# A change to a kernel

A Trainium2 kernel in raw Bass. Each change is traced through the code before it is run; then its result is given, and at the end why.

## The inputs

From the reference program:

~~~python
kernel_name = 'mk_adaln_d1_jaxref_r4_20a058'
_drawn_inputs = setup_inputs
def setup_inputs(seed: int=0):
    np.random.seed(seed)
    _w = jnp.asarray
    def _L0_attn_setup():
        import jax, jax.numpy as jnp
        import numpy as np
        EPS = 1e-06
        key = jax.random.key(seed)
        ks = jax.random.split(key, 8)
        B, S, D = (4, 512, 256)
        sc = 1.0 / np.sqrt(D)
        return {'x_seq': jax.random.normal(ks[0], (B, S, D), jnp.float32), 'Wq': jax.random.normal(ks[1], (D, D), jnp.float32) * sc, 'bq': jax.random.normal(ks[2], (D,), jnp.float32) * 0.01, 'Wk': jax.random.normal(ks[3], (D, D), jnp.float32) * sc, 'bk': jax.random.normal(ks[4], (D,), jnp.float32) * 0.01, 'Wv': jax.random.normal(ks[5], (D, D), jnp.float32) * sc, 'bv': jax.random.normal(ks[6], (D,), jnp.float32) * 0.01, 'gamma': jnp.float32(0.9)}
    _L0_attn_in = _L0_attn_setup()
    def _L0_ffn_setup():
        import jax, jax.numpy as jnp
        import numpy as np
        D_MODEL, D_FF, N_EXP = (256, 1024, 8)
        key = jax.random.key(seed)
        ks = jax.random.split(key, 8)
        s = lambda fan_in: 1.0 / np.sqrt(fan_in)
        x = jax.random.normal(ks[0], (4, 512, D_MODEL), dtype=jnp.float32)
        Wr = jax.random.uniform(ks[1], (N_EXP, D_MODEL), jnp.float32, -s(D_MODEL), s(D_MODEL))
        br = jax.random.uniform(ks[2], (N_EXP,), jnp.float32, -s(D_MODEL), s(D_MODEL))
        W1 = jax.random.uniform(ks[3], (N_EXP, D_FF, D_MODEL), jnp.float32, -s(D_MODEL), s(D_MODEL))
        b1 = jax.random.uniform(ks[4], (N_EXP, D_FF), jnp.float32, -s(D_MODEL), s(D_MODEL))
        W2 = jax.random.uniform(ks[5], (N_EXP, D_MODEL, D_FF), jnp.float32, -s(D_FF), s(D_FF))
        b2 = jax.random.uniform(ks[6], (N_EXP, D_MODEL), jnp.float32, -s(D_FF), s(D_FF))
        return {'x': x, 'Wr': Wr, 'br': br, 'W1': W1, 'b1': b1, 'W2': W2, 'b2': b2}
    _L0_ffn_in = _L0_ffn_setup()
    _L0_c = _w((lambda *s: np.random.randn(*s).astype(np.float32) * 0.05)(2, 256))
    _L0_wmod = _w((lambda *s: np.random.randn(*s).astype(np.float32) * 0.05)(256, 6 * 256) * 256 ** (-0.5))
    _d = {'L0_attn_x_seq': _L0_attn_in['x_seq'], 'L0_attn_Wq': _L0_attn_in['Wq'], 'L0_attn_bq': _L0_attn_in['bq'], 'L0_attn_Wk': _L0_attn_in['Wk'], 'L0_attn_bk': _L0_attn_in['bk'], 'L0_attn_Wv': _L0_attn_in['Wv'], 'L0_attn_bv': _L0_attn_in['bv'], 'L0_attn_gamma': _L0_attn_in['gamma'], 'L0_ffn_Wr': _L0_ffn_in['Wr'], 'L0_ffn_br': _L0_ffn_in['br'], 'L0_ffn_W1': _L0_ffn_in['W1'], 'L0_ffn_b1': _L0_ffn_in['b1'], 'L0_ffn_W2': _L0_ffn_in['W2'], 'L0_ffn_b2': _L0_ffn_in['b2'], 'L0_c': _L0_c, 'L0_wmod': _L0_wmod}
    _x0 = _d['L0_attn_x_seq']
    _d['L0_attn_x_seq'] = jax.random.normal(jax.random.fold_in(jax.random.key(seed), 1), (2, 2048, 256), dtype=_x0.dtype)
    del _x0
    return _d
def setup_inputs(seed=0):
    import zlib
    import numpy as np
    out = dict(_drawn_inputs(seed))
    spreads = {}
    factors = {'L0_attn_Wq': 5.674,
     'L0_attn_bq': 8.0,
     'L0_attn_Wk': 4.985,
     'L0_attn_bk': 8.0,
     'L0_attn_bv': 8.0,
     'L0_ffn_br': 3.467,
     'L0_ffn_b1': 8.0,
     'L0_ffn_b2': 8.0}
    for name, (base, spread) in spreads.items():
        noise = np.random.default_rng([zlib.crc32(name.encode()), seed]).standard_normal(out[name].shape)
        drawn = base * np.exp(spread * noise) if base else spread * noise
        out[name] = jnp.asarray(drawn.astype(out[name].dtype))
    for name, factor in factors.items():
        out[name] = (out[name] * factor).astype(out[name].dtype)
    return out
~~~

## The kernel

This version passes the check below. Parts that the changes do not touch are left out, as marked.

~~~python
from contextlib import ExitStack
import numpy as np
import concourse.bass as bass
from concourse import mybir
F32 = mybir.dt.float32
F16 = mybir.dt.float16
I32 = mybir.dt.int32
ALU = mybir.AluOpType
ACT = mybir.ActivationFunctionType
AX_X, AX_XY = mybir.AxisListType.X, mybir.AxisListType.XY
P = 128
B, S, D = 2, 2048, 256
DK = D // P
NE, F = 8, 1024
FK = F // P
NTOK = B * S
NCH = NTOK // P
NT = NCH + NE - 1
# ... lines 19 to 28 left out
for _name, _n in (("ident", P), ("before", P), ("ones", P), ("slot_no", P), ("tile_no", NT), ("weight8", NE),
# ... lines 30 to 43 left out
def constants():
# ... lines 45 to 53 left out
    put("tile_no", np.arange(NT)[None, :])
# ... lines 55 to 59 left out
def need(eng, sem, count):
    if isinstance(count, int) and count <= 0:
        return
    eng.wait_ge(sem, count)
# ... lines 64 to 83 left out
AHEAD = 2
# ... lines 85 to 91 left out
def build(nc, x, wqkv, wv_rows, bqkv, gamma, wr, brb, w_raw, b1, b2b, c_t, wmod, consts, out):
    rows = nc.dram_tensor("token_rows", [NTOK, 2 * D], F32, kind="Internal").ap()
    with ExitStack() as ctx:
        def sb(name, shape, dt=F32):
            return ctx.enter_context(nc.sbuf_tensor(name, shape, dt))
        def sem(name):
            return ctx.enter_context(nc.semaphore(name))
        bank = {n: ctx.enter_context(nc.psum_tensor(f"ps_{n}", [P, 512], F32))
                for n in ("o0", "o1", "qk", "va", "x", "k")}
# ... lines 101 to 116 left out
        b1_sb = sb("b1_sb", [P, NE, FK])
        b2_sb = sb("b2_sb", [P, NE, D])
# ... lines 119 to 126 left out
        slot_token = sb("slot_token", [P, NT], I32)
        slot_late = sb("slot_late", [P, NT])
        slot_early = sb("slot_early", [P, NT])
        tile_matrix = sb("tile_matrix", [P, NT], I32)
# ... lines 131 to 163 left out
        tok = cut(8, 2 * D)
        hid = cut(FK, P)
        done_rows = cut(4, D)
        gate_now = cut(4, D)
        gate_part = cut(2, D)
        tok_s = cut(4, DK * P)
        hid_s = cut(2, FK * P)
        consts_now = cut(8, FK + 2)
        assert at[0] <= 11360
        tile_consts = sb("tile_consts", [P, NE, FK + 2])
        tok_parts = tok_s.bitcast(F16).rearrange("p r (i k t) -> p r i k t", i=2, k=DK)
        hid_parts = hid_s.bitcast(F16).rearrange("p r (i f t) -> p r i f t", i=2, f=FK)
# ... lines 176 to 206 left out
        den_eps, head_bits = scales[:, 12:13], scales[:, 13:14]
        scale_qk = sb("scale_qk", [P, DK, B])
        squares = gate_b.bitcast(F16)
        c16 = sb("c16", [P, 3 * P + NT + NCH], F16)
        code16 = c16[:, 3 * P + NT:3 * P + NT + NCH]
        before_less_all16, ones16 = c16[:, 0:P], c16[:, P:2 * P]
        slot_no16, tile_no16 = c16[:, 2 * P:3 * P], c16[:, 3 * P:3 * P + NT]
        def con(name):
            a, b = COLS[name]
            return cst[:, a:b]
        ident = con("ident")
        s_const, s_x = sem("constants_landed"), [sem(f"x_landed_{b}") for b in range(4)]
        s_cmod = [sem(f"wmod_part_landed_{i}") for i in range(3)]
        s_gamma, s_wqkv, s_misc, s_b2 = (sem("gamma_landed"), sem("wqkv_landed"), sem("biases_landed"),
                                         sem("b2_landed"))
        s_floor = sem("w_floors_ready")
        s_filler = sem("filler_cleared")
        s_hot, s_minus, s_numbers, s_distance, s_act_bits, s_tokens = map(sem, (
            "tiles_hot", "minus_slot_ready", "token_numbers_ready", "slot_distance_ready",
            "last_slots_hot", "slot_tokens_ready"))
        s_wr = sem("wr_landed")
        s_qkm, s_qks, s_ss, s_wvm, s_wvs, s_sv, s_whq, s_whv, s_hhs, s_decayed = map(sem, (
            "qk_bound_lane", "qk_bound_all", "qk_scale_ready", "v_bound_lane", "v_bound_all", "v_scale_ready",
            "qk_weights_hi", "v_weights_hi", "h_hi_ready", "decay_scaled"))
        s_late, s_bias_v = sem("late_setup_done"), sem("bias_v_ready")
        s_gat, s_vb, s_rows, s_rows_sb, s_gbt, s_gbrow, s_gb_sb = map(sem, (
            "gate_a_ready", "v_bias_gated", "mod_rows_done", "mod_rows_ready", "gate_b_ready", "gate_b_rows_done",
            "gate_b_rows_ready"))
        s_wraw, s_c = sem("w_raw_landed"), sem("c_landed")
        s_piece = sem("w_sums_cleared")
# ... lines 237 to 242 stand in the diff
            "b1_max_lane", "x_scale_step", "x_scale_ready",
            "consts16_ready", "hid_hi_ready", "hid_lo_ready", "tok_hi_ready", "tok_lo_ready"))
        s_tx = sem("tokens_transposed")
        s_cexp, s_csilu, s_modt, s_modt_ready = (sem("c_exp_ready"), sem("c_silu_ready"), sem("mod_t_done"),
                                                 sem("mod_t_ready"))
        s_garow, s_u, s_usum, s_gu, s_wvx, s_wvb, s_wqk = map(sem, (
            "gate_a_rows_done", "router_scaled", "router_sums_done", "router_gated",
            "router_through_v_done", "v_weights_ready", "qk_weights_ready"))
        s_bqkp, s_bqk, s_vbias, s_setup_read, s_wvr = map(sem, (
            "qk_bias_done", "qk_bias_ready", "v_bias_done", "setup_banks_read", "wv_rows_landed"))
        s_xe = sem("x_routed_ready")
        s_setup = sem("setup_step")
        s_pow = sem("power_step")
        s_marks = sem("marks")
        s_decay, s_init = sem("decay_ready"), sem("state_cleared")
        (s_st1, s_mv1, s_rs1s, s_rs1, s_xn1, s_xt, s_ht) = map(sem, (
            "stats1", "mean_var1", "rstd1_step", "rstd1", "xn1_ready", "x_transposed", "h_t_ready"))
        (s_qkp, s_vp, s_q, s_k, s_qg, s_v) = map(sem, (
            "qk_projected", "v_projected", "q_ready", "k_ready", "qg_ready", "v_ready"))
        (s_kx, s_kg, s_sc, s_att) = map(sem, ("k_transposed", "kg_ready", "scores_done", "att_ready"))
        (s_o, s_kv, s_state, s_den, s_rden, s_x1) = map(sem, (
            "attended_done", "kv_done", "state_ready", "den_ready", "rden_ready", "x1_ready"))
        (s_st2, s_mv2, s_rs2s, s_rs2, s_xn2, s_h2s, s_h2) = map(sem, (
            "stats2", "mean_var2", "rstd2_step", "rstd2", "xn2_ready", "h2_step", "h2_ready"))
        s_lgr = sem("logits_ready")
        s_sx = [sem(f"x1_stored_{b}") for b in range(B)]
        s_sh = [sem(f"h2_stored_{b}") for b in range(B)]
        s_route, s_chosen, s_rank, s_bits, s_ids, s_routed = map(sem, (
            "route_step", "chosen_ready", "ranks_done", "slots_hot", "ids_done", "routed"))
        s_in = [sem(f"tokens_gathered_{r}") for r in range(8)]
        s_out = [sem(f"rows_scattered_{r}") for r in range(4)]
        (s_idx, s_prep, s_hp, s_ha, s_hd, s_hx, s_hta, s_htd, s_y, s_ys, s_done) = map(sem, (
            "tokens_cleared", "tile_constants_step",
            "hidden_done", "hidden_ready_act", "hidden_ready_dve", "hidden_transposed", "hid_t_ready_act",
            "hid_t_ready_dve", "y_done", "y_step", "rows_done"))
        scratch = arena[:, 8 * 2 * D:11360]
        chosen16 = sb("chosen16", [P, NCH * NE], F16)[:]
        within = sb("within_expert", [P, NE * NCH], F16)
        pick = sb("pick", [P, NCH * (NE + 2)])
        top, best = pick[:, 0:NCH], pick[:, NCH:2 * NCH]
        hot = pick[:, 2 * NCH:NCH * (NE + 2)].rearrange("p (n e) -> p n e", e=NE)
        chosen_ne = chosen16.rearrange("p (e n) -> p n e", e=NE)
        minus_slot = scratch[:, 3392 + NCH * NT // 2:3392 + NCH * NT // 2 + NCH]
        distance = scratch[:, 6144:7168].bitcast(F16).rearrange("p (n s) -> p n s", s=P)
        in_tile = scratch[:, 2112:2112 + NCH * NT // 2].bitcast(F16).rearrange("p (n t) -> p n t", t=NT)
        in_slot = scratch[:, 4096:4096 + NCH * P // 2].bitcast(F16).rearrange("p (n s) -> p n s", s=P)
        block = ctx.enter_context(nc.Block())
        def att_item(k, u, lag):
            return item(k, u, lag, B, NCH)
        def ffn_item(k, u, lag):
            return item(k, u, lag, FFN[0], NT)
        def alone(eng, *waits):
            for w, c in waits:
                need(eng, w, c)
                eng.sem_inc(s_marks, 1)
        def matrix_at(k, lag):
            m = k - lag
            return m if not isinstance(m, int) or 0 <= m < NM else None
        def squared(m):
            return m + 1 + (HALVES - 1) * max(m + 1 - LANDS, 0)
        def landing(m):
            return (m + STAGES - 1 - (NM - 1) % STAGES) % STAGES + NM + 1 - STAGES
        def piece(v, i):
            return v[:, i * (MW // PIECES):(i + 1) * (MW // PIECES)]
        def raw_piece(m, i):
# ... lines 308 to 313 stand in the diff
            alone(eng, (s_wraw, 16 * m), (s_wlo, m - STAGES + 1))
            eng.dma_start(raw_w[:, bass.ds(landing(m), 1), :].rearrange("p a c -> p (a c)"),
                          w_raw[bass.ds(m, 1)].rearrange("a p c -> p (a c)")).then_inc(s_wraw, 16)
        def token_row(g, r):
            return r * S + g * P
        @block.sync
        def _(sp):
            sp.dma_start(c_sb, c_t).then_inc(s_c, 16)
            def slot(k, u):
                if it := att_item(k, u, LOAD):
                    n, g, r = it
                    alone(sp, (s_x[n % 4], n // 4 * 16), (s_x1, n - 7))
                    sp.dma_start(x_sb[:, r, g % 4, 0:D],
                                 x[bass.ds(token_row(g, r), P), :]).then_inc(s_x[n % 4], 16)
                    if n == 1:
                        sp.dma_start(cst[:], consts).then_inc(s_const, 16)
                        sp.dma_start(wqkv_sb, wqkv).then_inc(s_wqkv, 16)
                        sp.dma_start(bqkv_sb[:], bqkv).then_inc(s_wqkv, 16)
                        sp.dma_start(wr_sb[:], wr).then_inc(s_wr, 16)
                    if n == 3:
                        sp.dma_start(br_sb[:], brb).then_inc(s_misc, 16)
                        sp.dma_start(b1_sb[:], b1).then_inc(s_misc, 16)
                        sp.dma_start(wv_rows_sb, wv_rows).then_inc(s_wvr, 16)
                if (k, u) in FIRST_LOADS:
                    if k < 0:
                        sp.wait_ge(s_wqkv, 32)
                    load_matrix(sp, FIRST_LOADS.index((k, u)))
                if u == 0 and STAGES - 1 <= k < NM - 1:
                    load_matrix(sp, k + 1)
                if it := att_item(k, u, ATTEND):
                    n, g, r = it
                    alone(sp, (s_sx[r], g * 16), (s_x1, n + 1))
                    sp.dma_start(rows[bass.ds(token_row(g, r), P), 0:D], x1_sb[:, r, g % 2, 0:D]).then_inc(s_sx[r], 16)
                if isinstance(k, int) and (k, u) == (1, 0):
                    sp.dma_start(b2_sb[:], b2b).then_inc(s_b2, 16)
                if it := att_item(k, u, NORM2):
                    n, g, r = it
                    alone(sp, (s_sh[r], g * 16), (s_h2, n + 1))
                    sp.dma_start(rows[bass.ds(token_row(g, r), P), D:2 * D], h2[:, r, :]).then_inc(s_sh[r], 16)
            slots(sp, *ATT, slot)
        @block.gpsimd
        def _(pool):
# ... lines 356 to 358 left out
            def inverse_deviations(j, s_mv, mv, rs, s_step, s_ready):
                q = j % 2
                pool.wait_ge(s_mv, 2 * j + 2)
                pool.tensor_tensor(rs[:, q, :, 0], mv[:, q, :, 1], fixed[:, 1:2].to_broadcast([P, B]),
                                   ALU.add).then_inc(s_step, 1)
# ... lines 364 to 371 left out
            for i, value in enumerate((-0.5, LN_EPS)):
                pool.memset(fixed[:, i:i + 1], value).then_inc(s_init, 1)
            pool.wait_ge(s_init, INIT)
            def slot(k, u):
# ... lines 376 to 383 left out
                if it := att_item(k, u, NORM2):
# ... lines 385 to 393 left out
                    pool.tensor_tensor(h2[:, r, :], xn2[:, r, :], shift_b[:, r, :], ALU.add).then_inc(s_h2, 1)
# ... lines 395 to 412 left out
            pool.tensor_tensor(in_tile[:, by_act:NCH, :], in_tile[:, by_act:NCH, :],
                               code16[:, by_act:NCH].unsqueeze(2).to_broadcast([P, ACT_CHUNKS, NT]),
                               ALU.mult).then_inc(s_numbers, 1)
            pool.wait_ge(s_wscale, NM)
            of_scale = w_scale[:].rearrange("p (e a) -> p e a", a=2)
            of_unscale = w_unscale[:].rearrange("p (e a) -> p e a", a=2)
            pool.tensor_tensor(tile_consts[:, :, 0:FK], b1_sb[:], of_scale[:, :, 1:2].to_broadcast([P, NE, FK]),
                               ALU.mult).then_inc(s_prep, 1)
            pool.tensor_tensor(tile_consts[:, :, FK:FK + 1], of_unscale[:, :, 0:1], of_unscale[:, :, 1:2],
                               ALU.mult).then_inc(s_prep, 1)
            pool.memset(tile_consts[:, :, FK + 1:FK + 2], 0.0).then_inc(s_prep, 1)
            pool.wait_ge(s_prep, 3)
            pool.tensor_tensor(tile_consts[:, :, 0:FK], tile_consts[:, :, 0:FK],
                               hid_unit.unsqueeze(2).to_broadcast([P, NE, FK]), ALU.mult).then_inc(s_prep, 1)
            pool.tensor_tensor(tile_consts[:, :, FK:FK + 1], tile_consts[:, :, FK:FK + 1],
                               y_unit.unsqueeze(2).to_broadcast([P, NE, 1]), ALU.mult).then_inc(s_prep, 1)
            pool.wait_ge(s_prep, 5)
            pool.wait_ge(s_tokens, 1)
            def slot(k, u):
                done, ahead = ffn_item(k, u, 1), ffn_item(k, u, -6)
                if ahead:
                    n, g, r = ahead
                    need(pool, s_done, n - 7)
                    need(pool, s_in[r], 16 * g)
                    pool.indirect_dma_start(tok[:, r, :], None, rows,
                                            bass.IndirectOffsetOnAxis(slot_token[:, n:n + 1], 0),
                                            bounds_check=NTOK - 1, oob_is_err=False).then_inc(s_in[r], 16)
                    if n == 0:
                        pool.wait_ge(s_routed, 1)
                    m = pool.value_load(tile_matrix[0:1, n:n + 1], min_val=0, max_val=NM - 2)
                    consts_of = tile_consts[:].rearrange("p e (a f) -> p (e a) f", a=2)[:, bass.ds(m, 2), :]
# ... lines 444 to 453 stand in the diff
                                            done_rows[:, r % 4, :], None, bounds_check=NTOK - 1,
                                            oob_is_err=False).then_inc(s_out[n % 4], 16)
            slots(pool, *FFN, slot)
            for r in range(4):
                pool.wait_ge(s_out[r], 16 * ((NT + 3 - r) // 4))
        @block.scalar
        def _(act):
            act.dma_start(gamma_sb, gamma).then_inc(s_gamma, 16)
            for i, (a, b) in enumerate(((0, 2 * D), (2 * D, 5 * D), (5 * D, 6 * D))):
                act.dma_start(wmod_sb[:, :, a:b], wmod[:, :, a:b]).then_inc(s_cmod[i], 16)
            act.wait_ge(s_c, 16)
            act.activation(c_exp, c_sb, ACT.Exp, scale=-1.0).then_inc(s_cexp, 1)
            def square_matrix(k):
                if (m := matrix_at(k, MAX)) is None:
                    return
                act.wait_ge(s_wraw, 16 * (m + 1))
                if m == 0:
                    act.wait_ge(s_piece, 1)
                if m < LANDS:
                    act.activation(w[:, m, 0, :], raw_w[:, landing(m), :], ACT.Square,
                                   accum_out=w_piece[:, m, 0:1]).then_inc(s_wboth, 1)
                    return
                for i in range(HALVES):
                    need(act, s_wboth, squared(m - 1) + i)
                    half = raw_w[:, landing(m), i * (MW // HALVES):(i + 1) * (MW // HALVES)]
                    act.activation(squares, half.rearrange("p (b c) -> p b c", b=B), ACT.Square,
                                   accum_out=w_piece[:, m, i:i + 1]).then_inc(s_wboth, 1)
            def hi_piece(k, u, j, last=False):
                if (m := matrix_at(k, HI)) is not None:
                    if isinstance(m, int) and (m == NM - 1) != last:
# ... lines 484 to 489 left out
                    act.activation(part_piece(m, 0, i), raw_piece(m, i), ACT.Copy,
                                   scale=w_scale[:, bass.ds(m, 1)]).then_inc(s_whi, 1)
            def slot(k, u):
                if it := att_item(k, u, SCORE):
# ... lines 494 to 501 left out
                    if n == 0:
                        act.wait_ge(s_rows, 1)
                        for b, rows_b in enumerate((shift_b, scale_b)):
# ... lines 505 to 563 left out
            for j in range(ACT_CHUNKS // 8):
                of_batch = slice(8 * j, 8 * j + 8)
# ... lines 566 to 574 left out
            def hidden(n, r, h):
                act.wait_ge(s_hp, 2 * n + h + 1)
                act.wait_ge(s_ready, n + 1)
                need(act, s_hlo, 2 * n + h - 1)
                for f in range(4 * h, 4 * h + 4):
                    last = act.activation(hid[:, f, :], bank[("qk", "va")[h]][:, (f % 4) * P:(f % 4 + 1) * P],
                                          ACT.Relu, bias=consts_now[:, r, f:f + 1], scale=HID_SCALE)
                last.then_inc(s_ha, 1)
            def hidden_hi(n, r, h):
                act.wait_ge(s_ha, 2 * n + h + 1)
                need(act, s_y, n - 1)
                act.activation(hid_parts[:, r % 2, 0, 4 * h:4 * h + 4, :], hid[:, 4 * h:4 * h + 4, :],
                               ACT.Copy).then_inc(s_hhi, 1)
            def early_gate(n):
                need(act, s_gate, n - 1)
# ... lines 590 to 593 left out
            def slot(k, u):
                if (it := ffn_item(k, u, -1)) and it[0] > 0:
                    early_gate(it[0])
                if it := ffn_item(k, u, 0):
# ... lines 598 to 600 left out
                if it := ffn_item(k, u, 0):
                    hidden(it[0], it[2], 1)
                    hidden_hi(it[0], it[2], 1)
            def token_hi(k, u):
                if it := ffn_item(k, u, -AHEAD):
# ... lines 606 to 611 left out
        def _(dve):
# ... lines 613 to 619 left out
            step(dve.tensor_scalar(c_exp, c_exp, 1.0, None, ALU.add))
# ... lines 621 to 627 left out
            def powers():
                dve.wait_ge(s_const, 16)
                dve.wait_ge(s_gamma, 16)
                step(dve.tensor_tensor_scan(decay[:], gamma_sb.to_broadcast([P, P]), con("ident"), 0.0,
                                            ALU.mult, ALU.add))
# ... lines 633 to 648 left out
            def first_mods():
                dve.wait_ge(s_modt, 1)
                dve.tensor_copy(shift_at, mods_of(0, 1))
                dve.tensor_scalar(scale_at, mods_of(1, 2), 1.0, None, ALU.add).then_inc(s_modt_ready, 1)
            def gate(to, raw):
# ... lines 654 to 656 left out
                return dve.scalar_tensor_tensor(to, tiny_sign, -1.0, tiny_mag, ALU.add, ALU.mult)
            def each_expert(by_width):
                return by_width.unsqueeze(3).to_broadcast([P, DK, B, NE])
            def router_scale():
# ... lines 661 to 664 left out
                dve.tensor_scalar(scale_bt, mods_of(4, 5), 1.0, None, ALU.add)
# ... lines 666 to 678 left out
            def power_of_two(largest, scale, whole, back):
                step(dve.tensor_scalar(head_bits.bitcast(I32), largest.bitcast(I32), EXPONENT, None, ALU.bitwise_and))
                step(dve.tensor_scalar(scale.bitcast(I32), head_bits.bitcast(I32), -1.0, float((TOP + 254) * EXP_ONE),
                                       ALU.mult, ALU.add))
                dve.tensor_scalar(back.bitcast(I32), head_bits.bitcast(I32), float(-(TOP + 10) * EXP_ONE), None, ALU.add)
# ... lines 684 to 719 left out
            def router_centre():
                dve.wait_ge(s_usum, 1)
                sums = bank["va"][:, 32:32 + B * NE].rearrange("p (b e) -> p b e", b=B)
                step(dve.scalar_tensor_tensor(u_t[:], sums.unsqueeze(1).to_broadcast([P, DK, B, NE]), -1.0 / D, u_t[:],
                                              ALU.mult, ALU.add))
                dve.wait_ge(s_gat, 1)
                dve.tensor_tensor(gu_t[:], u_t[:], each_expert(gate_at), ALU.mult).then_inc(s_gu, 1)
            def projection_biases():
# ... lines 728 to 730 left out
                step(dve.tensor_tensor(bqk_t[:], sums[:, 0:2 * DK], of_width[:, 0:2 * DK].to_broadcast([P, 2 * DK, B]),
                                       ALU.add))
                dve.tensor_scalar(bqk_t[:], bqk_t[:], qk_all, None, ALU.mult).then_inc(s_bqk, 1)
                step(dve.tensor_tensor(vb_t[:], sums[:, 2 * DK:3 * DK],
                                       of_width[:, 2 * DK:3 * DK].to_broadcast([P, DK, B]), ALU.add))
# ... lines 736 to 753 left out
            def setup_read():
# ... lines 755 to 758 left out
                dve.tensor_tensor(logit_c[:], of_late[:, 0:B * NE].rearrange("p (b e) -> p b e", b=B),
                                  br_sb[:].unsqueeze(1).to_broadcast([P, B, NE]), ALU.add).then_inc(s_setup_read, 1)
# ... lines 761 to 765 left out
            def scale_of(largest, scale, unscale, s_step, base, s_to):
                dve.tensor_scalar(bits.bitcast(I32), largest.bitcast(I32), EXPONENT, None,
                                  ALU.bitwise_and).then_inc(s_step, 1)
                dve.wait_ge(s_step, base + 1)
                dve.tensor_scalar(scale.bitcast(I32), bits.bitcast(I32), -1.0, float((TOP + 254) * EXP_ONE),
                                  ALU.mult, ALU.add)
                dve.tensor_scalar(unscale.bitcast(I32), bits.bitcast(I32), float(-TOP * EXP_ONE), None,
                                  ALU.add).then_inc(s_to, 1)
            def token_scale():
                step(dve.scalar_tensor_tensor(x_most[:, 2:3], x_all[:, 0:1], float(D) ** 0.5, x_all[:, 1:2],
                                              ALU.mult, ALU.add))
# ... lines 777 to 785 left out
                step(dve.scalar_tensor_tensor(w_most, b1_max[:, 0:1], float(P), w_most, ALU.mult, ALU.add))
            def consts16():
                dve.tensor_copy(c16[:, 0:P], con("before"))
                dve.tensor_copy(c16[:, P:2 * P], con("ones"))
                dve.tensor_copy(code16, con("token_code"))
                step(dve.tensor_copy(c16[:, 2 * P:3 * P + NT], cst[:, COLS["slot_no"][0]:COLS["tile_no"][1]]))
            def lo_piece(k, u, j, last=False):
# ... lines 793 to 796 left out
                last = dve.scalar_tensor_tensor(part_piece(m, 1, i), raw_piece(m, i), w_scale[:, bass.ds(m, 1)],
# ... lines 798 to 800 left out
            def scale_matrix(m):
# ... lines 802 to 805 left out
                dve.tensor_scalar(w_scale[:, m:m + 1].bitcast(I32), bits.bitcast(I32), float(-EXP_ONE),
                                  float((TOP + 190) * EXP_ONE), ALU.mult, ALU.add)
                dve.tensor_scalar(w_unscale[:, m:m + 1].bitcast(I32), bits.bitcast(I32), float(EXP_ONE),
                                  float((64 - TOP) * EXP_ONE), ALU.mult, ALU.add).then_inc(s_wscale, 1)
# ... lines 810 to 856 left out
            def slot(k, u):
# ... lines 858 to 861 left out
                if attend:
# ... lines 863 to 865 left out
                    dve.tensor_scalar(den[:, r, 0:1], o[:, DX:DZ], den_eps, None, ALU.add).then_inc(s_den, 1)
# ... lines 867 to 872 left out
                if score:
                    n = score[0]
                    dve.wait_ge(s_sc, n + 1)
                    if u == 1 and (m := matrix_at(k, MAX)) is not None:
                        dve.tensor_reduce(w_most, bank["va"][:, W_AT:W_AT + HALVES + 1], AX_X, ALU.add).then_inc(s_wmax, 1)
                    need(dve, s_o, n - 1)
                    dve.tensor_tensor(att[:, score[2], :], bank["va"][:, DV:DV + P], decay[:], ALU.mult).then_inc(s_att, 1)
                if attend:
# ... lines 881 to 886 left out
                    dve.scalar_tensor_tensor(x1_sb[:, r, q, :], o[:, 0:DX], den[:, r, 1:2], x_sb[:, r, g % 4, :],
                                             ALU.mult, ALU.add).then_inc(s_x1, 1)
                first_mean_var(k, u)
                if attend:
                    n, g, r = attend
                    if n < CARRIED:
                        dve.wait_ge(s_kv, n + 1)
                        dve.scalar_tensor_tensor(state[:, r, :, 0:DZ], state[:, r, :, 0:DZ], power[:, P - 1:P],
                                                 bank_kv[:, :, 0:DZ], ALU.mult, ALU.add).then_inc(s_state, 1)
# ... lines 896 to 903 left out
                if it := att_item(k, u, LOGIT):
# ... lines 905 to 909 left out
                    dve.scalar_tensor_tensor(logits[:, n, :], x1_sb[:, r, g % 2, D:DX], rs2[:, g % 2, r, 1:2],
                                             logit_c[:, r, :], ALU.mult, ALU.add).then_inc(s_lgr, 1)
                if it := att_item(k, u, PROJ):
# ... lines 913 to 920 left out
                    dve.tensor_tensor(v_ext[:, r, 0:DX], bank["va"][:, 0:DX], bias_v[:, r, :], ALU.add).then_inc(s_v, 1)
# ... lines 922 to 950 left out
            late = scratch[:, 1696:1696 + NT * NE].rearrange("p (t e) -> p t e", e=NE)
            tile_f = scratch[:, 2016:2016 + NT]
            token_f, empty_f = scratch[:, 2056:2056 + NT], scratch[:, 640:640 + NT]
# ... lines 954 to 959 left out
            hop(dve.tensor_tensor_scan(upto, within[:], bank["va"][:, 0:NE * NCH], 0.0, ALU.mult, ALU.add))
            hop(dve.tensor_tensor(place, bank["qk"][:, 0:NE * NCH], upto, ALU.add))
            hop(dve.tensor_tensor(place, place, chosen16, ALU.mult))
            hop(dve.tensor_reduce(pos, place.rearrange("p (e n) -> p n e", e=NE), AX_X, ALU.add))
# ... lines 964 to 969 left out
            hop(dve.tensor_scalar(count_i, upto[:, NCH - 1:NE * NCH:NCH], float(P - 1), None, ALU.add))
            hop(dve.tensor_scalar(count_i, count_i, 7, None, ALU.arith_shift_right))
            hop(dve.tensor_copy(full, count_i))
            hop(dve.tensor_tensor_scan(upto_tile, one.to_broadcast([P, NE]), full, 0.0,
                                       ALU.mult, ALU.add))
# ... lines 975 to 978 left out
            hop(dve.tensor_reduce(tile_base, place.rearrange("p (e n) -> p n e", e=NE), AX_X, ALU.add))
            hop(dve.tensor_tensor(pos_tile16, pos_tile, tile_base, ALU.add))
            dve.tensor_tensor(in_tile, pos_tile16.unsqueeze(2).to_broadcast([P, NCH, NT]),
                              tile_no16.unsqueeze(1).to_broadcast([P, NCH, NT]), ALU.is_equal).then_inc(s_hot, 1)
# ... lines 983 to 987 left out
            hop(dve.tensor_tensor(late[:, :, 0:NE - 1], con("tile_no").unsqueeze(2).to_broadcast([P, NT, NE - 1]),
                                  upto_tile[:, 0:NE - 1].unsqueeze(1).to_broadcast([P, NT, NE - 1]), ALU.is_ge))
            hop(dve.tensor_reduce(tile_f, late[:, :, 0:NE - 1], AX_X, ALU.add))
            hop(dve.tensor_scalar(tile_matrix[:], tile_f, 2.0, None, ALU.mult))
            dve.wait_ge(s_ids, 1)
            code = bank["x"][:, 0:NT]
            hop(dve.tensor_scalar(empty_f, code, 0.0, float(NTOK // 2 + 1), ALU.is_equal, ALU.mult))
            hop(dve.scalar_tensor_tensor(token_f, code, 0.0, empty_f, ALU.is_lt, ALU.add))
            dve.scalar_tensor_tensor(slot_token[:], code, float(NTOK // 2 - 1), token_f, ALU.add,
                                     ALU.add).then_inc(s_tokens, 1)
            dve.tensor_scalar(slot_late[:], code, 0.5, None, ALU.is_ge)
            dve.tensor_scalar(slot_early[:], code, 0.0, None, ALU.is_lt).then_inc(s_routed, 1)
            for i in range(PIECES):
                lo_piece(NM + i // 2, 1 - i // 2, i % 2, last=True)
            dve.wait_ge(s_wlo, NM)
            dve.wait_ge(s_idx, 1)
            dve.wait_ge(s_b2, 16)
            dve.wait_ge(s_gb_sb, 1)
            def hidden_lo(n, r, h):
                dve.wait_ge(s_hhi, 2 * n + h + 1)
                dve.tensor_tensor(hid_parts[:, r % 2, 1, 4 * h:4 * h + 4, :], hid[:, 4 * h:4 * h + 4, :],
                                  hid_parts[:, r % 2, 0, 4 * h:4 * h + 4, :], ALU.subtract).then_inc(s_hlo, 1)
            matrix_of = {}
            def last_tile(it):
                return isinstance(it[0], int) and it[0] == NT - 1
            def copy_w1(m, n, i):
                if i == 1:
                    need(dve, s_hp, 2 * n)
                of = w[:, bass.ds(m + 1, 1)].rearrange("p a i (h f) -> p (a i h) f", h=DK)
                now = w1_now.rearrange("p i (h f) -> p (i h) f", h=DK)
                dve.tensor_copy(now[:, :, i * F // 2:(i + 1) * F // 2],
                                of[:, :, i * F // 2:(i + 1) * F // 2]).then_inc(s_w1, 1)
            def matrix_number(n):
                matrix_of[n] = dve.value_load(tile_matrix[0:1, n:n + 1], min_val=0, max_val=NM - 2)
                return matrix_of[n]
            def whole_gate(n):
# ... lines 1024 to 1033 stand in the diff
                    m = matrix_number(it[0])
                    copy_w1(m, it[0], 0)
                    whole_gate(it[0])
                    if cur := ffn_item(k, u, 0):
                        hidden_lo(cur[0], cur[2], 0)
                    copy_w1(m, it[0], 1)
                if it := ffn_item(k, u, -AHEAD):
                    n, g, r = it
                    dve.wait_ge(s_thi, n + 1)
# ... lines 1043 to 1054 stand in the diff
                    dve.scalar_tensor_tensor(done_rows[:, r % 4, :], bank[f"o{n % 2}"][:, 0:D], consts_now[:, r, FK:FK + 1],
                                             b2_of.rearrange("p a d -> p (a d)"), ALU.mult, ALU.add).then_inc(s_ys, 1)
                    dve.wait_ge(s_gate, n + 1)
# ... lines 1058 to 1068 stand in the diff
            def keep_busy(name, count):
                for _ in range(count):
                    pe.matmul(bank[name][:, 0:512], filler[:, 0:P], filler[:], start=True, stop=True)
            pe.wait_ge(s_filler, 1)
            keep_busy("va", 11)
            pe.wait_ge(s_csilu, 1)
            pe.wait_ge(s_cmod[0], 16)
            def wide(out, a, n):
                return out[:, a:a + P].rearrange("p (r n) -> p r n", n=n)
            def again(columns, n):
                return columns.unsqueeze(1).to_broadcast([P, P // n, n])
            def mod_widths(name, i, j, at_m=0):
                for m in range(i * DK, j * DK):
                    for k in range(DK):
                        last = pe.matmul(wide(bank[name], at_m + m * B, B), wmod_sb[:, k, m * P:(m + 1) * P],
                                         again(c_silu[:, k, :], B), start=(k == 0), stop=(k == DK - 1))
                last.then_inc(s_modt, 1)
            def each_lane(column):
                return column.to_broadcast([P, P])
            def rows_of_width(out, by_width):
                for b in range(B):
                    for c in range(DK):
                        last = pe.matmul(out[:, b, c * P:(c + 1) * P], each_lane(by_width[:, c, b:b + 1]), ident,
                                         start=True, stop=True)
                return last
            def both(name):
                return bank[name].rearrange("p (b d) -> p b d", b=B)
            def transpose_x(n, r):
                pe.wait_ge(s_xn1, n + 1)
                need(pe, s_ht, n)
                for h in range(DK):
# ... lines 1100 to 1111 left out
            keep_busy("o1", 5)
# ... lines 1113 to 1118 left out
            keep_busy("o1", 4)
# ... lines 1120 to 1160 left out
            def slot(k, u):
# ... lines 1162 to 1207 left out
                if it := att_item(k, u, PROJ):
# ... lines 1209 to 1215 left out
                    for m in range(2):
                        for c in range(DK):
                            for q, (a, b) in enumerate(PARTS):
# ... lines 1219 to 1222 left out
                    last.then_inc(s_qkp, 1)
                    need(pe, s_wvb, min(n + 1, B))
                    need(pe, s_att, n)
                    need(pe, s_xe, n)
                    for q, (a, b) in enumerate(PARTS):
                        for h in range(DK):
                            last = pe.matmul(bank["va"][:, 0:DV], h_t[:, r, b, h, :], wv_b[:, r, a, h, :],
                                             start=(q == 0 and h == 0), stop=(q == 2 and h == DK - 1))
                    last.then_inc(s_vp, 1)
                if (it := att_item(k, u, XPOSE)) and it[0] > 0:
                    transpose_x(it[0], it[2])
                if (k, u) == (0, 0):
                    setup_rows()
            slots(pe, *ATT, slot)
            pe.wait_ge(s_chosen, 1)
            pe.matmul(bank["qk"][:, 0:NE * NCH], before_less_all16, chosen16, start=True, stop=True)
            pe.matmul(bank["va"][:, 0:NE * NCH], ones16, chosen16, start=True, stop=True).then_inc(s_rank, 1)
            pe.wait_ge(s_gbt, 1)
            pe.wait_ge(s_x1, NCH)
            rows_of_width(both("o0"), gate_bt).then_inc(s_gbrow, 1)
            pe.wait_ge(s_kg, CARRIED)
            keep_busy("k", 30)
            pe.wait_ge(s_hot, 1)
            for n in range(NCH):
                if n == NCH - ACT_CHUNKS:
                    pe.wait_ge(s_numbers, 1)
                if n >= NCH - ACT_CHUNKS and n % 8 == 0:
                    pe.wait_ge(s_act_bits, (n - NCH + ACT_CHUNKS) // 8 + 1)
                elif n % 8 == 0:
                    pe.wait_ge(s_bits, n // 8 + 1)
# ... lines 1253 to 1259 stand in the diff
                need(pe, s_tlo, n - 1)
# ... lines 1261 to 1269 stand in the diff
                if it := ffn_item(k, u, 0):
                    n, g, r = it
                    pe.wait_ge(s_tlo, n + 1)
                    for i, name in enumerate(("qk", "va")):
                        pe.wait_ge(s_w1, 2 * n + i + 1)
                        need(pe, s_ha, 2 * n + i - 1)
                        for f in range(4 * i, 4 * i + 4):
                            for q, (a, b) in enumerate(parts):
                                for h in range(DK):
                                    at_w = h * F + f * P
                                    last = pe.matmul(bank[name][:, (f % 4) * P:(f % 4 + 1) * P],
# ... lines 1281 to 1293 stand in the diff
                        for q, (a, b) in enumerate(parts):
                            last = pe.matmul(bank[f"o{n % 2}"][:, 0:D], hid_parts[:, r % 2, b, f, :],
                                             w[:, bass.ds(m, 1), a, f * D:(f + 1) * D].rearrange("p a d -> p (a d)"),
                                             start=(f == 0 and q == 0), stop=(f == FK - 1 and q == 2))
                    last.then_inc(s_y, 1)
            slots(pe, *FFN, slot)
def kernel(L0_attn_x_seq, L0_attn_Wq, L0_attn_bq, L0_attn_Wk, L0_attn_bk, L0_attn_Wv, L0_attn_bv, L0_attn_gamma,
           L0_ffn_Wr, L0_ffn_br, L0_ffn_W1, L0_ffn_b1, L0_ffn_W2, L0_ffn_b2, L0_c, L0_wmod):
    import concourse.bacc as bacc
    from concourse.bass_utils import run_bass_kernel_spmd
    def by_width(a):
        a = np.asarray(a)
        return np.moveaxis(a.reshape(*a.shape[:-1], -1, P), -1, 0)
    def rows_of(a, shape):
        return np.broadcast_to(np.asarray(a).reshape(1, -1), (P, int(np.prod(shape)))).reshape(P, *shape)
    qkv = np.stack([np.asarray(w) for w in (L0_attn_Wq, L0_attn_Wk, L0_attn_Wv)])
    consts = constants()
    laid = {
        "x": np.asarray(L0_attn_x_seq).reshape(NTOK, D),
        "wqkv": by_width(qkv).transpose(0, 1, 3, 2),
        "wv_rows": np.asarray(L0_attn_Wv).reshape(DK, P, D).transpose(1, 0, 2),
        "bqkv": by_width(np.stack([np.asarray(L0_attn_bq), np.asarray(L0_attn_bk), np.asarray(L0_attn_bv)])),
        "gamma": rows_of(L0_attn_gamma, (1,)),
        "wr": by_width(L0_ffn_Wr).transpose(0, 2, 1),
        "brb": rows_of(L0_ffn_br, (NE,)),
        "w_raw": np.stack([
            by_width(L0_ffn_W2).transpose(1, 0, 3, 2).reshape(NE, P, MW),
            by_width(L0_ffn_W1).transpose(1, 0, 3, 2).reshape(NE, P, MW),
        ], 1).reshape(NM, P, MW),
        "b1": by_width(L0_ffn_b1),
# ... lines 1324 to 1338 left out
~~~

## The check

Each version is built for the chip and then run in the instruction-level simulator with its race detector on. The run must end, and the outputs must be finite and agree with the reference within bounds. A version can fail by a data race, a semaphore race, a deadlock, NaN or inf, wrong values, a read of memory that it has not written, or a refusal by the build. The simulator fills memory that was never written with NaN and refuses most reads of bytes that still belong to an earlier tile.

## Change 1, to the kernel above

~~~diff
--- before.py
+++ after.py
@@ -237,6 +237,7 @@
         (s_wboth, s_wmax, s_wbits, s_wscale, s_whi, s_wlo) = map(sem, (
             "w_max_lane", "w_max_all", "w_scale_step", "w_scale_ready", "w_hi_ready", "w_lo_ready"))
         s_ready = sem("tile_constants_all_ready")
+        s_half, s_last = sem("last_tile_half_gated"), sem("last_tile_half_done")
         s_w1 = sem("w1_half_copied")
         s_gpart, s_gate = sem("gate_part_ready"), sem("gate_ready")
         s_bound, s_xstep, s_xscale, s_c16, s_hhi, s_hlo, s_thi, s_tlo = map(sem, (
@@ -308,6 +309,8 @@
             return piece(raw_w[:, bass.ds(landing(m), 1), :].rearrange("p a c -> p (a c)"), i)
         def part_piece(m, part, i):
             return piece(w[:, bass.ds(m, 1), part, :].rearrange("p a c -> p (a c)"), i)
+        def last_half(c):
+            return bank[(f"o{(NT - 1) % 2}", "kv1")[c]]
         def tile_t(n):
             return bank[("x", "kv0")[n % 2]][:, 0:DK * P]
         def load_matrix(eng, m):
@@ -444,10 +447,12 @@
                     pool.tensor_copy(consts_now[:, r, :], consts_of.rearrange("p a f -> p (a f)")).then_inc(s_ready, 1)
                 if done:
                     n, g, r = done
-                    pool.wait_ge(s_ys, 2 * n + 2)
                     if n < NT - 1:
+                        pool.wait_ge(s_ys, 2 * n + 2)
                         pool.tensor_tensor(done_rows[:, r % 4, :], done_rows[:, r % 4, :], tok[:, r, 0:D],
                                            ALU.add).then_inc(s_done, 1)
+                    else:
+                        pool.wait_ge(s_last, 1)
                     pool.wait_ge(s_done, n + 1)
                     need(pool, s_out[n % 4], 16 * (n // 4))
                     pool.indirect_dma_start(out, bass.IndirectOffsetOnAxis(slot_token[:, n:n + 1], 0),
@@ -1024,10 +1029,31 @@
                 dve.wait_ge(s_gpart, n + 1)
                 dve.scalar_tensor_tensor(gate_now[:, n % 4, :], gate_b[:, 1, :], slot_late[:, n:n + 1],
                                          gate_part[:, n % 2, :], ALU.mult, ALU.add).then_inc(s_gate, 1)
+            def last_tile_rows(n, g, r):
+                rows_now, base = done_rows[:, r % 4, :], tok[:, r, 0:D]
+                need(dve, s_out[r % 4], 16 * (2 * g + r // 4))
+                dve.wait_ge(s_in[r], 16 * (g + 1))
+                b2_of = b2_sb[:].rearrange("p e (a d) -> p (e a) d", a=2)[:, bass.ds(matrix_of[n], 2), :]
+                dve.wait_ge(s_gate, n + 1)
+                dve.tensor_tensor(rows_now, b2_of.rearrange("p a d -> p (a d)"), gate_now[:, r % 4, :],
+                                  ALU.mult).then_inc(s_ys, 1)
+                dve.wait_ge(s_ys, 2 * n + 1)
+                dve.tensor_tensor(base, base, rows_now, ALU.add).then_inc(s_ys, 1)
+                dve.wait_ge(s_ys, 2 * n + 2)
+                for c in range(DK):
+                    of_half = slice(c * P, (c + 1) * P)
+                    dve.wait_ge(s_y, n + 1 + c)
+                    dve.scalar_tensor_tensor(rows_now[:, of_half], last_half(c)[:, 0:P],
+                                             consts_now[:, r, FK:FK + 1], gate_now[:, r % 4, of_half], ALU.mult,
+                                             ALU.mult).then_inc(s_half, 1)
+                    dve.wait_ge(s_half, c + 1)
+                    if c == DK - 1:
+                        dve.wait_ge(s_done, n)
+                    dve.tensor_tensor(rows_now[:, of_half], rows_now[:, of_half], base[:, of_half],
+                                      ALU.add).then_inc((s_last, s_done)[c], 1)
             m = matrix_number(0)
             copy_w1(m, 0, 0)
             copy_w1(m, 0, 1)
-            whole_gate(0)
             def slot(k, u):
                 if (it := ffn_item(k, u, -1)) and it[0] > 0:
                     alone(dve, (s_hp, 2 * it[0] - 1))
@@ -1043,12 +1069,17 @@
                     dve.scalar_tensor_tensor(tok_parts[:, r % 4, 1], tile_t(n).rearrange("p (k t) -> p k t", k=DK),
                                              x_scale, tok_parts[:, r % 4, 0], ALU.mult,
                                              ALU.subtract).then_inc(s_tlo, 1)
+                    if n == 0:
+                        whole_gate(0)
                 if it := ffn_item(k, u, 0):
                     if last_tile(it):
                         hidden_lo(it[0], it[2], 0)
                     hidden_lo(it[0], it[2], 1)
                 if it := ffn_item(k, u, 1):
                     n, g, r = it
+                    if n == NT - 1:
+                        last_tile_rows(n, g, r)
+                        return
                     alone(dve, (s_out[r % 4], 16 * (2 * g + r // 4)), (s_y, n + 1))
                     m = matrix_of[n]
                     b2_of = b2_sb[:].rearrange("p e (a d) -> p (e a) d", a=2)[:, bass.ds(m, 2), :]
@@ -1058,11 +1089,6 @@
                     dve.wait_ge(s_ys, 2 * n + 1)
                     dve.tensor_tensor(done_rows[:, r % 4, :], done_rows[:, r % 4, :], gate_now[:, r % 4, :],
                                       ALU.mult).then_inc(s_ys, 1)
-                    if n == NT - 1:
-                        dve.wait_ge(s_ys, 2 * n + 2)
-                        dve.wait_ge(s_done, n)
-                        dve.tensor_tensor(done_rows[:, r % 4, :], done_rows[:, r % 4, :], tok[:, r, 0:D],
-                                          ALU.add).then_inc(s_done, 1)
             slots(dve, *FFN, slot)
         @block.tensor
         def _(pe):
@@ -1253,7 +1279,7 @@
                 last = pe.matmul(bank["x"][:, 0:NT], in_slot[:, n, :], in_tile[:, n], start=(n == 0),
                                  stop=(n == NCH - 1))
             last.then_inc(s_ids, 1)
-            keep_busy("k", 22)
+            keep_busy("k", 27)
             pe.wait_ge(s_routed, 1)
             def transpose_tokens(n, g, r):
                 pe.wait_ge(s_in[r], 16 * (g + 1))
@@ -1261,9 +1287,20 @@
                 for h in range(DK):
                     last = pe.transpose(tile_t(n)[:, h * P:(h + 1) * P], tok[:, r, D + h * P:D + (h + 1) * P], ident)
                 last.then_inc(s_tx, 1)
-            for n in range(AHEAD):
-                transpose_tokens(n, 0, n)
+            transpose_tokens(0, 0, 0)
+            keep_busy("k", 6)
             pe.wait_ge(s_wlo, NM)
+            def last_rows(n, r, m):
+                for c in range(DK):
+                    for f in range(FK):
+                        if c == 0 and f == FK // 2:
+                            pe.wait_ge(s_hlo, 2 * n + 2)
+                        for q, (a, b) in enumerate(parts):
+                            at_w = f * D + c * P
+                            last = pe.matmul(last_half(c)[:, 0:P], hid_parts[:, r % 2, b, f, :],
+                                             w[:, bass.ds(m, 1), a, at_w:at_w + P].rearrange("p a d -> p (a d)"),
+                                             start=(f == 0 and q == 0), stop=(f == FK - 1 and q == 2))
+                    last.then_inc(s_y, 1)
             parts = ((0, 0), (0, 1), (1, 0))
             matrix_of = {0: pe.value_load(tile_matrix[0:1, 0:1], min_val=0, max_val=NM - 2)}
             def slot(k, u):
@@ -1281,13 +1318,18 @@
                                                      w1_now[:, a, at_w:at_w + P], tok_parts[:, r % 4, b, h, :],
                                                      start=(q == 0 and h == 0), stop=(q == 2 and h == DK - 1))
                         last.then_inc(s_hp, 1)
-                        if i == 0 and (ahead := ffn_item(k, u, -AHEAD)):
+                        if i == 0 and n == 0:
+                            transpose_tokens(1, 0, 1)
+                        elif (i == 0 or n == 0) and (ahead := ffn_item(k, u, -AHEAD)):
                             transpose_tokens(*ahead)
                 if it := ffn_item(k, u, 1):
                     n, g, r = it
-                    pe.wait_ge(s_hlo, 2 * n + 2)
+                    pe.wait_ge(s_hlo, 2 * n + 2 - (n == NT - 1))
                     need(pe, s_ys, 2 * n - 3)
                     m = matrix_of[n]
+                    if n == NT - 1:
+                        last_rows(n, r, m)
+                        return
                     for f in range(FK):
                         if f == FK // 2 and n + 1 < NT:
                             matrix_of[n + 1] = pe.value_load(tile_matrix[0:1, n + 1:n + 2], min_val=0, max_val=NM - 2)
~~~

### Trace

1. Hunks in order.
- Two semaphores are added, `s_half` and `s_last`.
- `last_half(c)` names `o0` ((39-1)%2 = 0) and `kv1`.
- Pool: for tile 38 the `s_ys` wait becomes `s_last` ≥ 1, with `s_done` ≥ 39 kept.
- DVE: `last_tile_rows` is added, touching `done_rows`, `tok`, `b2_sb`, `gate_now`, `consts_now`, `s_ys`, `s_half`, `s_last` and `s_done`.
- DVE: `whole_gate(0)` moves behind the lo part of tile 0. Tile 38 takes the new path and returns, and its old final add is removed.
- PE: busy counts change in bank `k`. Tile 1 is transposed inside tile 0's work, and tile 2 after its second half.
- PE: `last_rows` splits tile 38's output into two 128-column groups with two `s_y` increments.

2. Sizes and indices. NCH = 32, NT = 39, last n = 38. There are eight `s_in` and eight `tok` slots, so n = 38 gives g = 4, r = 6. The FFN code indexes `slot_token[:, n:n + 1]` and `bank[f"o{n % 2}"]`, which take plain ints, so `2 * n + 2 - (n == NT - 1)` is plain integer arithmetic: 77 at n = 38, 2n+2 elsewhere.

3. Does `bank["kv1"]` exist? The printed dictionary names six banks; `bank["kv0"]` is used by `tile_t`, and `bank_kv[:, :, 0:DZ]` is read with two parts. The line that adds the pair is left out. Six banks plus two make the eight that PSUM has, which fits but is not proof.

4. PE start order. Tile 0 is transposed after `s_routed`, so bank `x` is no longer read as `code`. Six fillers into `k` follow, then `s_wlo`. Slot 0 waits `s_tlo` ≥ 1, `s_w1` ≥ 1 and no `s_ha`, runs half 0, and sets `s_hp` to 1. Then tile 1 goes to `kv0`, with `need(pe, s_tlo, 0)` void. Half 1 wants `s_w1` ≥ 2, set by `copy_w1(m, 0, 1)` before the slots. Then tile 2 goes to `x` with `s_tlo` ≥ 1, already met. Slot 1 takes the `i == 0` branch and transposes tile 3. No tile is skipped or repeated: 0, 1, 2, 3 and on.

5. Can this order deadlock? DVE at position -2 does lo(0), which needs only `s_thi` 1, hence `s_tx` 1. At position -1 it waits `s_thi` 2, hence `s_tx` 2, which PE gives after half 0 of tile 0. That half needs lo(0) and the first `s_w1`, both earlier on DVE. ScalarE may sit in its hi part for tile 1 before any `hidden(0)`, but PE's tile 0 asks nothing of `hidden`. For tile 2, PE waits on nothing from ScalarE's position 0. The chain has no cycle.

6. The moved `whole_gate(0)` waits `s_gpart` ≥ 1. ScalarE's place for `early_gate(0)` is left out. If it came as late as after the hi part of tile 1, that part still completes: lo(0) was issued before the gate, so PE advances to `s_tx` 2. The gate order stays 0, 1, 2, because `whole_gate(1)` comes at position 0. `gate_now[0]` is first read by DVE for tile 0 at position 1, behind `dve.wait_ge(s_gate, n + 1)`.

7. Is reuse of the transpose banks or `tok_parts` weakened? Tile 3 goes to `kv0` with `need(pe, s_tlo, 2)`, after lo(1) has read it. lo waits for hi, so both readers are covered. `tok_parts` slot 0 is rewritten for tile 4 after `s_tx` 5, which PE posts after tile 2's first half. MATMULs complete in program order by the Trainium skill's TensorE page, so tile 0's reads are over.

8. The six extra fillers read `filler` while ScalarE may write hi(0) into `tok_s`. The placement of `filler` is left out. The 22 earlier fillers already overlapped pool gathers into `tok` and DVE writes, so only an alias with `tok_s` would newly matter. Nothing printed shows one. Bank `k` had fillers at this stage already, and no printed line of another engine reads it here.

9. PE tile 38. `s_hlo` ≥ 77 means half 0's hi and lo exist: DVE's `last_tile` branch issues lo half 0 first, and that waits `s_hhi` 77. Before f = 4 in c = 0 comes `s_hlo` ≥ 78, which covers f = 4..7 for both column halves. `need(pe, s_ys, 73)` is tile 36's read of `o0` (2*36+1), so `o0` is free. `matrix_of[38]` is loaded during tile 37's output loop.

10. Operands: `at_w = f*D + c*P` selects columns c*128..c*128+127 of row block f, a 128-wide part of the old D-wide slice. Each group has one start (f = 0, q = 0) and one stop, in separate banks. By the PSUM page a start clears flags only in its own bank, so the c = 1 start in `kv1` cannot disturb `o0`.

11. Collision question: DVE reads `o0` after `s_y` 39 while PE writes `kv1`, which is a different bank. DVE reads `kv1` after `s_y` 40. Tile 37's read is in `o1`. The last printed attention reads of `bank_kv` are DVE work before its routing phase, and PE has since waited on `s_routed` from DVE. `tile_t` uses `kv0` only.

12. DVE tile 38. `s_out[2]` ≥ 16*(8+1) = 144: scatters 2, 6, ..., 34 are nine, so `done_rows[2]` is free. `s_in[6]` ≥ 80: gathers 6, 14, 22, 30, 38 are five. `s_gate` ≥ 39 is whole gate 38. The product sets `s_ys` to 77 (76 after tile 37), and the wait is 77. The add into `base` sets 78, waited before `rows_now` is overwritten. PE's transpose reads columns D and up of `tok`, disjoint from `base`.

13. Column halves. c = 0: `s_y` 39, product, `s_half` 1 waited, add, `s_last` 1. c = 1: `s_y` 40, `s_half` 2 waited, `s_done` ≥ 38 waited, add sets 39. Each read-after-write on DVE has its wait, as the skill's VectorE page requires. `consts_now[:, 6, FK]` is ready: PE's `s_y` follows ScalarE's `s_ready` wait through `s_ha`, `s_hhi` and `s_hlo`. One PSUM input with SBUF others and a 4-byte output is legal.

14. Algebra: the old value was (y*u + b2)*gate + tok. The new one is y*u*gate + (tok + b2*gate). These are equal up to fp32 rounding.

15. Pool at tile 38 waits `s_last` 1 (columns 0..127) and `s_done` 39 (columns 128..255), then scatters. Its own 38 `s_done` increments precede DVE's one through the `s_done` 38 wait, so value 39 has one meaning. Tile 37's `s_ys` ≥ 76 wait is still in its branch, and `s_in` reaches DVE directly, so the dropped wait leaves no gap.

16. Early returns: in both slots nothing but tile 38's replaced work follows. The extra `s_y` increment harms no other printed wait; ScalarE's `need(act, s_y, n - 1)` tops out at 37.

17. Weighing: no failure found. The riskiest new access is DVE reading `kv1` while it was last an attention bank, closed by `dve.wait_ge(s_y, n + 1 + c)`, with PE's write behind `s_routed`. What remains rests on the unseen definition of `kv1` and placement of `filler`. The forecast is a pass.

Verdict before the run: it passes the check (chance of passing: 88 in 100).

### Result

The version passed the check. It also gave the right result on a Trainium2 chip.

## Why change 1 passed

A near version failed with a data race:

~~~text
PsumBankConflict: PSUM bank conflict (core 0): DVE READ(ps_o0) and the earlier PE WRITE(ps_o0) both use PSUM bank 0, partitions 0-31, and nothing orders them: the earlier instruction is PE instruction #4408 and engine DVE is only synchronized with PE instructions through #4396.
Prior Instruction I-16972 :  PE Matmult out=[dt.float32@ps_o0_set+128:[[512, 128], [1, 128]]] in=[dt.float16@w_set:R[PE_tmp_16970][[69632, 128], [1, 128]], dt.float16@arena_set+17792:[[22720, 128], [1, 128]]] start_tensor_calc=False stop_tensor_calc=False tile_size=(128, 128) tile_position=(0, 0) 
[cut]
~~~

From that version to this one:

~~~diff
--- before.py
+++ after.py
@@ -310,4 +310,6 @@
         def part_piece(m, part, i):
             return piece(w[:, bass.ds(m, 1), part, :].rearrange("p a c -> p (a c)"), i)
+        def last_half(c):
+            return bank[(f"o{(NT - 1) % 2}", "kv1")[c]]
         def tile_t(n):
             return bank[("x", "kv0")[n % 2]][:, 0:DK * P]
@@ -1042,5 +1044,5 @@
                     of_half = slice(c * P, (c + 1) * P)
                     dve.wait_ge(s_y, n + 1 + c)
-                    dve.scalar_tensor_tensor(rows_now[:, of_half], bank[f"o{n % 2}"][:, of_half],
+                    dve.scalar_tensor_tensor(rows_now[:, of_half], last_half(c)[:, 0:P],
                                              consts_now[:, r, FK:FK + 1], gate_now[:, r % 4, of_half], ALU.mult,
                                              ALU.mult).then_inc(s_half, 1)
@@ -1048,6 +1050,6 @@
                     if c == DK - 1:
                         dve.wait_ge(s_done, n)
-                    last = dve.tensor_tensor(rows_now[:, of_half], rows_now[:, of_half], base[:, of_half], ALU.add)
-                    last.then_inc(s_last, 1) if c < DK - 1 else last.then_inc(s_done, 1)
+                    dve.tensor_tensor(rows_now[:, of_half], rows_now[:, of_half], base[:, of_half],
+                                      ALU.add).then_inc((s_last, s_done)[c], 1)
             m = matrix_number(0)
             copy_w1(m, 0, 0)
@@ -1296,5 +1298,5 @@
                         for q, (a, b) in enumerate(parts):
                             at_w = f * D + c * P
-                            last = pe.matmul(bank[f"o{n % 2}"][:, c * P:(c + 1) * P], hid_parts[:, r % 2, b, f, :],
+                            last = pe.matmul(last_half(c)[:, 0:P], hid_parts[:, r % 2, b, f, :],
                                              w[:, bass.ds(m, 1), a, at_w:at_w + P].rearrange("p a d -> p (a d)"),
                                              start=(f == 0 and q == 0), stop=(f == FK - 1 and q == 2))
~~~

The easiest break is tile 38's split output. At `dve.wait_ge(s_y, n + 1 + c)` with c = 0, DVE waits only for `s_y` 39. It then reads columns 0..127 while PE is free to run the c = 1 matmuls. `return bank[(f"o{(NT - 1) % 2}", "kv1")[c]]` puts c = 0 in `o0` and c = 1 in `kv1`, so DVE's read and PE's writes use different banks. The `kv1` read waits for `s_y` 40.

The near version put both halves in `bank[f"o{n % 2}"]`, at columns `c * P:(c + 1) * P`. Its message names a PE write to `ps_o0_set+128`, which is the c = 1 half. DVE is synchronized only through PE #4396, and the write is #4408. The DVE read is likely the c = 0 `scalar_tensor_tensor`. Disjoint columns do not help. The message objects to bank 0, partitions 0-31, and the Trainium skill's PSUM page says two engines collide per bank and 32-partition quadrant, whatever the addresses.

The second add is also sound. `dve.wait_ge(s_done, n)` makes Pool's 38 increments precede DVE's one, and `s_last` covers the first half for the scatter.

The trace in hindsight. The forecast was right. Step 11 decided it: DVE reads `o0` after `s_y` 39 while PE writes `kv1`. Step 10 supports it, as the two accumulation groups start in separate banks. Recounted and correct: `s_ys` 73, 77 and 78, `s_hlo` 77 and 78, `s_out[2]` 144 from nine scatters, `s_in[6]` 80, `s_done` 38 then 39.

Step 3 inferred `kv1` from two printed uses, and the build settles that it exists. Steps 6 and 8 rested on the unseen place of `early_gate(0)` and of `filler`. The pass settles both for the simulator, and the chip run gave the right result. Step 8 tested the six fillers and did not take up the rise from 22 to 27.

To carry over. When one tile's PSUM output is split so that another engine reads the first part while PE still writes the second, check that the parts lie in different banks (or quadrants), because disjoint columns of one bank still collide. Check also that each part's wait counts that part's own increment.
